# A change to a kernel

A Trainium2 kernel in Tile for eight cores. Each change is traced through the code before it is run; then its result is given, and at the end why.

## The inputs

From the reference program:

~~~python
kernel_name = 'mk_prb_d1_jaxref_r8_314585'
~~~

The reference program's inputs, by name, type and shape, before any split over the cores:

~~~text
L0_attn_x: bfloat16 [4, 1024, 256]
L0_attn_W_kvd: bfloat16 [256, 64]
L0_attn_b_kvd: bfloat16 [64]
L0_attn_W_ku: bfloat16 [64, 2048]
L0_attn_b_ku: bfloat16 [2048]
L0_attn_W_vu: bfloat16 [64, 2048]
L0_attn_b_vu: bfloat16 [2048]
L0_attn_W_kr: bfloat16 [64, 1024]
L0_attn_b_kr: bfloat16 [1024]
L0_attn_W_qd: bfloat16 [256, 192]
L0_attn_b_qd: bfloat16 [192]
L0_attn_W_qu: bfloat16 [192, 2048]
L0_attn_b_qu: bfloat16 [2048]
L0_attn_W_qr: bfloat16 [192, 1024]
L0_attn_b_qr: bfloat16 [1024]
L0_attn_W_o: bfloat16 [2048, 256]
L0_attn_b_o: bfloat16 [256]
L0_ffn_weight: bfloat16 [256, 256]
L0_ffn_bias: bfloat16 [256]
~~~

## The kernel

This version passes the check below. Lines that stand in the diff are not repeated here, as marked.

~~~python
import numpy as np
import concourse.bass as bass
import concourse.tile as tile
from concourse import mybir
F32 = mybir.dt.float32
F16 = mybir.dt.float16
BF = mybir.dt.bfloat16
I32 = mybir.dt.int32
ACT = mybir.ActivationFunctionType
ALU = mybir.AluOpType
AX = mybir.AxisListType
PSUM = bass.MemoryType.PSUM
ALL = [list(range(8))]
def input_shard_spec():
    hb = "hbm"
    return {
        "L0_attn_x": (("core_a", "core_b"), None, None),
        "L0_attn_W_ku": (None, hb),
        "L0_attn_b_ku": (hb,),
        "L0_attn_W_vu": (None, hb),
        "L0_attn_b_vu": (hb,),
        "L0_attn_W_kr": (None, hb),
        "L0_attn_b_kr": (hb,),
        "L0_attn_W_qu": (None, hb),
        "L0_attn_b_qu": (hb,),
        "L0_attn_W_qr": (None, hb),
        "L0_attn_b_qr": (hb,),
        "L0_attn_W_o": (hb, None),
    }
def _tables():
    inv = 1.0 / 10000.0 ** (np.arange(0, 64, 2) / 64.0)
    ang = inv[:, None] * np.arange(1024)[None, :]
    c, s = np.cos(ang), np.sin(ang)
    cos = np.concatenate([c, c, c, c], 0).astype(np.float16)
    sin = np.concatenate([-s, s, -s, s], 0).astype(np.float16)
    return np.stack([cos, sin], 1)
def kernel(tc, ins, outs):
    nc = tc.nc
    g = lambda n: ins["L0_attn_" + n]
    out = outs[0]
    sc = float(1.0 / np.sqrt(192.0))
    ET = mybir.EngineType
    tabs_d = nc.inline_tensor(_tables(), name="ropetab")
    eye = np.eye(128, dtype=np.float16)
    idp_d = nc.inline_tensor(np.stack([eye, eye[np.arange(128) ^ 32]], 1), name="idp")
    with (
        tc.tile_pool(name="cst", bufs=1) as cst,
        tc.tile_pool(name="wrk", bufs=2) as wrk,
# ... lines 49 to 59 stand in the diff
        wcat = cst.tile([128, 2, 256], BF, name="wcat")
        wkv = cst.tile([128, 1024], BF, name="wkv")
        wqua = cst.tile([128, 1024], BF, name="wqua")
        wqub = cst.tile([64, 1024], BF, name="wqub")
        brow = cst.tile([26, 128], BF, name="brow")
        wq1 = cst.tile([128, 512], BF, name="wq1")
        wq2 = cst.tile([128, 512], BF, name="wq2")
        wkr = cst.tile([128, 512], BF, name="wkr")
        tabs = cst.tile([128, 2, 1024], F16, name="tabs")
        wo = cst.tile([128, 8, 256], BF, name="wo")
        wf = cst.tile([128, 2, 256], BF, name="wf")
        bo = cst.tile([128, 2, 256], BF, name="bo")
        row = lambda ap, p=128: ap.rearrange("(t p) -> t p", p=p)
        S_.dma_start(xt[0][:, 0:2, :], xr[:, 0:2, :])
        A_.dma_start(xt[0][:, 2:4, :], xr[:, 2:4, :])
        A_.dma_start(idp[:], idp_d[:, :, :])
        A_.preload_act_table(ACT.Sqrt)
        S_.dma_start(wqua[:], g("W_qu")[0:128, :])
        S_.dma_start(wkv[0:64, :], g("W_ku")[:, :])
        S_.dma_start(wkv[64:128, :], g("W_vu")[:, :])
        S_.dma_start(wcat[:, :, 0:192], g("W_qd").rearrange("(k p) c -> p k c", p=128))
        S_.dma_start(wcat[:, :, 192:256], g("W_kvd").rearrange("(k p) c -> p k c", p=128))
        S_.dma_start(wqub[:], g("W_qu")[128:192, :])
        G_.dma_start(brow[16:17, :], row(g("b_qd")[0:128]))
        G_.dma_start(brow[17:18, 0:64], row(g("b_qd")[128:192], 64))
        G_.dma_start(brow[17:18, 64:128], row(g("b_kvd"), 64))
        G_.dma_start(brow[0:8, :], row(g("b_qu")))
        G_.dma_start(brow[8:12, :], row(g("b_qr")))
        G_.dma_start(brow[12:16, :], row(g("b_kr")))
        G_.dma_start(brow[18:26, :], row(g("b_vu")))
        S_.dma_start(wkr[64:128, :], g("W_kr")[:, :])
        S_.dma_start(wq1[:], g("W_qr")[0:128, :])
        S_.dma_start(wq2[0:64, :], g("W_qr")[128:192, :])
        S_.dma_start(tabs[:, :, 0:512], tabs_d[:, :, 0:512])
        S_.dma_start(xt[1][:], xr[:, 4:8, :])
        S_.dma_start(tabs[:, :, 512:1024], tabs_d[:, :, 512:1024])
        id16 = idp[:, 0, :]
        perm = idp[:, 1, :]
        idb = cst.tile([128, 128], BF, name="idb")
        cmask = cst.tile([128, 128], BF, name="cmask")
        mhalf = cst.tile([128, 4], F32, name="mhalf")
        a1 = cst.tile([128, 4, 2, 64], F16, name="a1")
        a2 = cst.tile([128, 4, 2, 64], F16, name="a2")
        xnT = [cst.tile([128, 2, 512], F16, name=f"xnT{h}") for h in range(2)]
        m0 = [cst.tile([128, 512], F16, name=f"m0_{h}") for h in range(2)]
        m1 = [cst.tile([128, 512], F16, name=f"m1_{h}") for h in range(2)]
        KQ = [cst.tile([128, 8, 2, 512], F16, name=f"KQ{h}") for h in range(2)]
        Vt = [cst.tile([128, 4, 65], F16, name=f"Vt{h}") for h in range(2)]
        bT = cst.tile([128, 26], F32, name="bT")
        bTh = cst.tile([128, 26], BF, name="bTh")
        bqr = cst.tile([128, 4], F32, name="bqr")
        wkvT = cst.tile([128, 8, 128], BF, name="wkvT")
        wquTa = cst.tile([128, 8, 128], BF, name="wquTa")
        wquTb = cst.tile([128, 8, 64], BF, name="wquTb")
        lb = cst.tile([128, 4], F32, name="lb")
        Mt = cst.tile([128, 4, 256], F16, name="Mt")
        bwT = cst.tile([128, 2, 256], F16, name="bwT")
        bsum = cst.tile([128, 256], F32, name="bsum")
        bias2 = cst.tile([128, 256], F32, name="bias2")
        xb = [cst.tile([128, 4, 256], F32, name=f"xb{h}") for h in range(2)]
        a1v = a1[:].rearrange("p t e k -> p t (e k)")
        a2v = a2[:].rearrange("p t e k -> p t (e k)")
        eps = cst.tile([128, 1], F32, name="eps")
        V_.memset(eps[:], 1e-5)
        V_.memset(mhalf[:], -0.5)
        V_.memset(wq2[64:128, :].bitcast(F32), 0.0)
        V_.memset(wkr[0:64, :].bitcast(F32), 0.0)
        V_.memset(a2[64:128].rearrange("p a b c -> p (a b c)").bitcast(F32), 0.0)
        V_.memset(cmask[:], 0.0)
        for h in range(2):
            V_.memset(Vt[h][:, :, 64:65], 1.0)
        class LN:
            def __init__(s, h):
                s.h = h
            def stats(s, lo, hi):
                if lo == 0:
                    s.st = wrk.tile([128, 4, 6], F32, name="st")
                for t in range(lo, hi):
                    V_.bn_stats(s.st[:, t, :], xt[s.h][:, t, :])
            def rstd(s):
                s.mv = wrk.tile([128, 4, 2], F32, name="mv")
                for t in range(4):
                    V_.bn_aggr(s.mv[:, t, :], s.st[:, t, :])
                ve = wrk.tile([128, 4], F32, name="ve")
                s.rs = wrk.tile([128, 4], F32, name="rs")
                if s.h == 0:
                    A_.activation(ve[:], s.mv[:, :, 1], ACT.Sqrt, bias=eps[:])
                    V_.reciprocal(s.rs[:], ve[:])
                    A_.preload_act_table(ACT.Exp)
                    return
                V_.tensor_scalar_add(ve[:], s.mv[:, :, 1], 1e-5)
                G_.tensor_tensor(s.rs[:], ve[:], mhalf[:], op=ALU.pow)
            def scale(s, eng):
                s.xn = wrk.tile([128, 4, 256], F16, name="xn")
                for t in range(4):
# ... lines 155 to 228 stand in the diff
                    T_.matmul(pw[:, j, :], perm, s.r[:, j, :], start=True, stop=True)
# ... lines 230 to 236 stand in the diff
                if direct:
                    V_.tensor_add(e, s.rc[0:64], s.w[0:64])
                    eng.tensor_add(o, s.rc[64:128], s.w[64:128])
                else:
                    ra = wrk.tile([128, 2, 512], F16, name="ra")
                    eng.tensor_add(ra[:], s.rc[:], s.w[:])
# ... lines 243 to 259 stand in the diff
        bwn = cst.tile([128, 2, 256], F16, name="bwn")
        def ffnw():
            al = cst.tile([128, 2], F32, name="al")
            V_.tensor_reduce(al[:], wf[:], axis=AX.X, op=ALU.add, apply_absolute_value=True)
            V_.tensor_scalar_mul(al[:], al[:], 1.0 / 512.0)
            V_.tensor_scalar(bwn[:], wf[:], 0.0, 2.0, op0=ALU.is_ge, op1=ALU.mult)
# ... lines 266 to 277 stand in the diff
        class Unit:
            def __init__(s, *parts):
                s.parts, s.nh, s.n, o = [], 0, 0, 0
                for i, heads in parts:
                    heads = list(heads)
                    nk = 128 * (i + 1)
                    st = 512 if i == 2 else nk
                    s.parts.append((i, heads, o, st, nk, s.nh, s.n))
                    o += st * len(heads)
                    s.nh += len(heads)
# ... lines 288 to 294 stand in the diff
                        q = KQ[hf][:, h, 1, ii * 128:(ii + 1) * 128]
                        for c in range(hf + 1):
                            n = min(512, nk - c * 512)
                            T_.matmul(s.S[:, o + c * 512:o + c * 512 + n], q, KQ[c][:, h, 0, 0:n],
                                      start=True, stop=(c != hf))
                        T_.matmul(s.S[:, o + i * 128:o + nk], idb[:], cmask[:], start=False, stop=True)
                        o += st
            def rowmax(s):
                s.nm = wrk.tile([128, 8], F32, name="nm", bufs=4)
                for i, heads, o, st, nk, e0, b0 in s.parts:
                    n = len(heads)
                    v = s.S[:, o:o + n * st].rearrange("p (e k) -> p e k", k=st)[:, :, 0:nk]
                    V_.tensor_reduce(s.nm[:, e0:e0 + n], v, axis=AX.X, op=ALU.max, negate=True)
            def exp(s):
                s.P = pp.tile([128, 8, 128], F16, name="P")
                for i, heads, o, st, nk, e0, b0 in s.parts:
                    for e in range(len(heads)):
# ... lines 312 to 320 stand in the diff
                        T_.transpose(Tp[:, b, :], s.P[:, b, :], id16)
            def copy(s):
                s.PT = pp.tile([128, 8, 128], F16, name="PT")
                for (Tp, lo, hi), f in zip(s.Tp, (V_.tensor_copy, A_.copy)):
                    f(s.PT[:, lo:hi, :], Tp[:, lo:hi, :])
            def pv(s, ctx, c0):
                for i, heads, o, st, nk, e0, b0 in s.parts:
                    for e in range(len(heads)):
                        for b in range(i + 1):
                            T_.matmul(ctx[:, c0, :], s.PT[:, b0 + b, :], Vt[b // 4][:, b % 4, :],
                                      start=(b == 0), stop=(b == i))
                        c0, b0 = c0 + 1, b0 + i + 1
        def norm(ctx, dsts):
            lo, hi = dsts[0][0], dsts[-1][1]
            rl = wrk.tile([128, 4], F32, name="rl", bufs=4)
            V_.reciprocal(rl[:, lo:hi], ctx[:, lo:hi, 64])
            def mul():
                for a, b, dst in dsts:
                    V_.tensor_mul(dst, ctx[:, a:b, 0:64],
                                  rl[:, a:b].unsqueeze(2).broadcast_to([128, b - a, 64]))
            return mul
# ... lines 342 to 373 stand in the diff
                i, cc = s.i, s.cc
                cc.wait_inc(cc.sems[i], 16, acquire=[every[i][:]])
                o = wrk.tile([128, 4, 256], BF, name="o")
                ev = every[i][:].rearrange("p (b e) c -> p b e c", e=2)
                dst = out[:, i * 128:(i + 1) * 128, :].rearrange("b p c -> p b c")
                for eng, q, lo, hi in ((V_, S_, 0, 2), (V_, A_, 2, 4)) if last else ((G_, S_, 0, 4),):
                    eng.tensor_add(o[:, lo:hi], ev[:, lo:hi, 0, :], ev[:, lo:hi, 1, :])
                    q.dma_start(dst[:, lo:hi], o[:, lo:hi])
        def body(cc):
            L0, L1 = LN(0), LN(1)
            L0.stats(0, 4)
            L0.rstd()
            V_.tensor_copy(idb[:], id16)
            G_.affine_select(cmask[:], cmask[:], pattern=[[-1, 128]], compare_op=ALU.is_ge,
                             fill=-1.0e9, base=0, channel_multiplier=1)
            G_.dma_start(wo[:], g("W_o").rearrange("(h d) c -> d h c", d=128))
            G_.dma_start(wf[:], ins["L0_ffn_weight"].rearrange("(t p) c -> p t c", p=128))
            G_.dma_start(bo[:, 0, :], g("b_o")[:].partition_broadcast(128))
            G_.dma_start(bo[:, 1, :], ins["L0_ffn_bias"][:].partition_broadcast(128))
            G_.tensor_add(bsum[:], bo[:, 0, :], bo[:, 1, :])
            def wtr(src, dst, n, p):
                p = p.bitcast(BF)[:, 0:8 * n].rearrange("p (h k) -> p h k", k=n)
                for h in range(8):
                    T_.transpose(p[:, h, :], src[:, h * 128:(h + 1) * 128], idb[0:n, 0:n])
                A_.copy(dst[:], p)
            L0.scale(V_)
# ... lines 400 to 415 stand in the diff
                T_.matmul(pa[0:64, 1, h // 2, 1 - h % 2, :], wquTb[:, h, :], wkvT[:, h, 0:64], start=True, stop=True)
            for h in range(8):
                e = 1 - h % 2
                T_.matmul(pl[e * 64:(e + 1) * 64, h // 2:h // 2 + 1], wkvT[:, h, 0:64], bTh[:, h:h + 1],
# ... lines 420 to 554 stand in the diff
~~~

## The check

Each version is built for the chip and then run in the instruction-level simulator with its race detector on. The run must end, and the outputs must be finite and agree with the reference within bounds. A version can fail by a data race, a semaphore race, a deadlock, NaN or inf, wrong values, a read of memory that it has not written, or a refusal by the build. The simulator fills memory that was never written with NaN and refuses most reads of bytes that still belong to an earlier tile. Tile gives a tile its slot at its first write; tiles of one tag take their slots in the order in which the code first writes them, while other ready work may be reordered; a deadlock over slots is found when the kernel is built.

## Change 1, to the kernel above

~~~diff
--- before.py
+++ after.py
@@ -49,11 +49,21 @@
         tc.tile_pool(name="pp", bufs=3) as pp,
         tc.tile_pool(name="psS", bufs=1, space=PSUM) as psS,
         tc.tile_pool(name="psT", bufs=1, space=PSUM) as psT,
-        tc.tile_pool(name="psM", bufs=2, space=PSUM) as psM,
+        tc.tile_pool(name="psM", bufs=1, space=PSUM) as psM,
         tc.tile_pool(name="psC", bufs=1, space=PSUM) as psC,
     ):
         S_, A_, V_, G_, T_ = nc.sync, nc.scalar, nc.vector, nc.gpsimd, nc.tensor
         SS = [psS.tile([128, 1024], F32, name=f"S{j}") for j in range(2)]
+        SS.append(psM.tile([128, 1024], F32, name="S2"))
+        cz = psC.tile([128, 512], F32, name="cz")
+        ring = [0]
+        def mb():
+            ring[0] ^= 1
+            return SS[2][:, ring[0] * 512:ring[0] * 512 + 512]
+        def v3(ap, k, dt=F32):
+            return ap.bitcast(dt).rearrange("p (b k) -> p b k", k=k)
+        def c4(n=4):
+            return v3(cz[:, 0:65 * n], 65)
         xr = g("x")[0].rearrange("(t p) c -> p t c", p=128)
         xt = [cst.tile([128, 4, 256], BF, name=f"xt{h}") for h in range(2)]
         idp = cst.tile([128, 2, 128], F16, name="idpt")
@@ -155,74 +165,69 @@
                     eng.tensor_scalar(s.xn[:, t, :], xt[s.h][:, t, :], s.mv[:, t, 0:1], s.rs[:, t:t + 1],
                                      op0=ALU.subtract, op1=ALU.mult)
             def tr(s):
-                px = psM.tile([128, 2, 512], F16, name="M")
+                px = v3(mb(), 512, F16)
                 for t in range(4):
                     for k in range(2):
                         T_.transpose(px[:, k, t * 128:(t + 1) * 128], s.xn[:, t, k * 128:(k + 1) * 128], id16)
-                V_.tensor_copy(xnT[s.h][:], px[:])
-        def proj(h, m, pool, nm):
-            pq = pool.tile([128, 512], F32, name=nm)
+                V_.tensor_copy(xnT[s.h][:], px)
+        def proj(h, m):
+            pq = mb()
             for k in range(2):
-                T_.matmul(pq[:], wcat[:, k, m * 128:(m + 1) * 128], xnT[h][:, k, :], start=(k == 0), stop=(k == 1))
-            def post():
-                if m == 0:
-                    A_.activation(m0[h][:], pq[:], ACT.Identity, bias=bT[:, 16:17])
-                    return
+                T_.matmul(pq, wcat[:, k, m * 128:(m + 1) * 128], xnT[h][:, k, :], start=(k == 0), stop=(k == 1))
+            if m == 1:
                 if h == 0:
-                    V_.tensor_scalar_add(m1[h][:], pq[:], bT[:, 17:18])
+                    V_.tensor_scalar_add(m1[h][:], pq, bT[:, 17:18])
                 else:
-                    A_.activation(m1[h][:], pq[:], ACT.Identity, bias=bT[:, 17:18])
+                    A_.activation(m1[h][:], pq, ACT.Identity, bias=bT[:, 17:18])
                 KTv = KQ[h][:, :, 0, :].rearrange("p (t e) s -> p t e s", e=2)
                 src = m1[h][64:128, :].unsqueeze(1).broadcast_to([64, 4, 512])
                 S_.dma_start(KTv[64:128, :, 0, :], src)
                 S_.dma_start(KTv[0:64, :, 1, :], src)
-            return post
-        def vals(h, pool, nm):
-            pv = pool.tile([128, 4, 128], F16, name=nm)
+            else:
+                A_.activation(m0[h][:], pq, ACT.Identity, bias=bT[:, 16:17])
+        def vals(h, b):
+            pv = v3(b[:, 0:256], 128, F16)
             for b in range(4):
                 T_.transpose(pv[:, b, :], m1[h][:, b * 128:(b + 1) * 128], id16)
-            return lambda: V_.tensor_copy(Vt[h][:, :, 0:64], pv[:, :, 64:128])
+            V_.tensor_copy(Vt[h][:, :, 0:64], pv[:, :, 64:128])
         class Prep:
             def __init__(s, h, t):
                 s.h, s.t = h, t
                 s.cs = slice(t * 128, (t + 1) * 128)
                 tb = tabs[:, :, h * 512:(h + 1) * 512].unsqueeze(2).broadcast_to([128, 2, 2, 512])
                 s.cos, s.sin = tb[:, 0], tb[:, 1]
-            def key(s, pool, nm):
+            def key(s):
                 s.r = wrk.tile([128, 2, 512], F16, name="raw", bufs=4)
-                p = pool.tile([128, 512], F32, name=nm)
-                T_.matmul(p[:], wkr[:, s.cs], m1[s.h][:], start=True, stop=True)
-                return lambda: A_.activation(s.r[:, 0, :], p[:], ACT.Identity, bias=bT[:, 12 + s.t:13 + s.t])
-            def qry(s, pool, nm, first=False):
-                p = pool.tile([128, 512], F32, name=nm)
-                T_.matmul(p[:], wq1[:, s.cs], m0[s.h][:], start=True, stop=False)
-                T_.matmul(p[:], wq2[:, s.cs], m1[s.h][:], start=False, stop=True)
+                p = mb()
+                T_.matmul(p, wkr[:, s.cs], m1[s.h][:], start=True, stop=True)
+                A_.activation(s.r[:, 0, :], p, ACT.Identity, bias=bT[:, 12 + s.t:13 + s.t])
+            def qry(s, first=False):
+                p = mb()
+                T_.matmul(p, wq1[:, s.cs], m0[s.h][:], start=True, stop=False)
+                T_.matmul(p, wq2[:, s.cs], m1[s.h][:], start=False, stop=True)
+                if first:
+                    V_.tensor_scalar(s.r[:, 1, :], p, sc, bqr[:, s.t:s.t + 1], op0=ALU.mult, op1=ALU.add)
+                else:
+                    A_.activation(s.r[:, 1, :], p, ACT.Identity, bias=bqr[:, s.t:s.t + 1], scale=sc)
                 s.w = wrk.tile([128, 2, 512], F16, name="sw", bufs=4)
                 s.rc = wrk.tile([128, 2, 512], F16, name="rc", bufs=4)
-                def post():
-                    if first:
-                        V_.tensor_scalar(s.r[:, 1, :], p[:], sc, bqr[:, s.t:s.t + 1], op0=ALU.mult, op1=ALU.add)
-                        return
-                    A_.activation(s.r[:, 1, :], p[:], ACT.Identity, bias=bqr[:, s.t:s.t + 1], scale=sc)
+                if not first:
                     for a, b in ((0, 32), (32, 0), (64, 96), (96, 64)):
                         S_.dma_start(s.w[a:a + 32], s.r[b:b + 32])
                     G_.tensor_mul(s.rc[:], s.r[:], s.cos)
-                return post
-            def lat(s, direct, pool, nm):
-                pl = pool.tile([128, 512], F32, name=nm)
-                T_.matmul(pl[:], a1v[:, s.t], m0[s.h][:], start=True, stop=False)
-                T_.matmul(pl[:], a2v[:, s.t], m1[s.h][:], start=False, stop=True)
+            def lat(s, direct):
+                pl = mb()
+                T_.matmul(pl, a1v[:, s.t], m0[s.h][:], start=True, stop=False)
+                T_.matmul(pl, a2v[:, s.t], m1[s.h][:], start=False, stop=True)
                 o, e = KQ[s.h][0:64, 2 * s.t + 1, 1, :], KQ[s.h][64:128, 2 * s.t, 1, :]
-                def post():
-                    if direct:
-                        A_.activation(e, pl[64:128], ACT.Identity, bias=lb[64:128, s.t:s.t + 1], scale=sc)
-                        A_.activation(o, pl[0:64], ACT.Identity, bias=lb[0:64, s.t:s.t + 1], scale=sc)
-                    else:
-                        tmp = wrk.tile([128, 512], F16, name="lat")
-                        A_.activation(tmp[:], pl[:], ACT.Identity, bias=lb[:, s.t:s.t + 1], scale=sc)
-                        S_.dma_start(o, tmp[0:64])
-                        S_.dma_start(e, tmp[64:128])
-                return post
+                if direct:
+                    A_.activation(e, pl[64:128], ACT.Identity, bias=lb[64:128, s.t:s.t + 1], scale=sc)
+                    A_.activation(o, pl[0:64], ACT.Identity, bias=lb[0:64, s.t:s.t + 1], scale=sc)
+                else:
+                    tmp = wrk.tile([128, 512], F16, name="lat")
+                    A_.activation(tmp[:], pl, ACT.Identity, bias=lb[:, s.t:s.t + 1], scale=sc)
+                    S_.dma_start(o, tmp[0:64])
+                    S_.dma_start(e, tmp[64:128])
             def fast(s):
                 pw = SS[1][:].rearrange("p (j k) -> p j k", j=2)
                 for j in range(2):
@@ -230,7 +235,7 @@
                 V_.tensor_mul(s.rc[:], s.r[:], s.cos)
                 V_.tensor_mul(s.w[:], pw, s.sin)
             def rope(s, direct, eng):
-                eng.tensor_mul(s.w[:], s.w[:], s.sin)
+                V_.tensor_mul(s.w[:], s.w[:], s.sin)
                 s.add(direct, eng)
             def add(s, direct, eng):
                 e, o = KQ[s.h][0:64, 2 * s.t, :, :], KQ[s.h][64:128, 2 * s.t + 1, :, :]
@@ -243,17 +248,17 @@
                     S_.dma_start(e, ra[0:64])
                     S_.dma_start(o, ra[64:128])
         def outw(j):
-            pm = psM.tile([128, 2, 256], F32, name="M")
+            pm = v3(mb(), 256)
             for h in range(4 * j, 4 * j + 4):
                 t, e = h // 2 - 2 * j, h % 2
                 T_.matmul(pm[e * 64:(e + 1) * 64, t, :], wkvT[:, h, 64:128], wo[:, h, :], start=True, stop=True)
-            return lambda: A_.copy(Mt[:, 2 * j:2 * j + 2, :], pm[:])
+            A_.copy(Mt[:, 2 * j:2 * j + 2, :], pm)
         def outb():
-            pb = psM.tile([128, 256], F32, name="M")
+            pb = mb()[:, 0:256]
             for h in range(8):
-                T_.matmul(pb[:], bTh[:, 18 + h:19 + h].broadcast_to([128, 128]), wo[:, h, :],
+                T_.matmul(pb, bTh[:, 18 + h:19 + h].broadcast_to([128, 128]), wo[:, h, :],
                           start=(h == 0), stop=(h == 7))
-            return lambda: V_.scalar_tensor_tensor(bias2[:], pb[:], 2.0, bsum[:], op0=ALU.mult, op1=ALU.add)
+            V_.scalar_tensor_tensor(bias2[:], pb, 2.0, bsum[:], op0=ALU.mult, op1=ALU.add)
         def resid():
             for h in range(2):
                 G_.tensor_add(xb[h][:], xt[h][:], bias2[:].unsqueeze(1).broadcast_to([128, 4, 256]))
@@ -266,12 +271,11 @@
             for t in range(2):
                 V_.tensor_scalar(bwn[:, t, :], bwn[:, t, :], 1.0, al[:, t:t + 1], op0=ALU.subtract, op1=ALU.mult)
         def ffnt():
-            p = psM.tile([128, 2, 256], F16, name="M")
+            p = v3(mb()[:, 0:256], 256, F16)
             for k in range(2):
                 for t in range(2):
                     T_.transpose(p[:, k, t * 128:(t + 1) * 128], bwn[:, t, k * 128:(k + 1) * 128], id16)
-            return lambda: V_.tensor_copy(bwT[:], p[:])
-        base = cst.tile([128, 8, 256], F32, name="base")
+            V_.tensor_copy(bwT[:], p)
         every = [cst.tile([128, 8, 256], BF, name=f"ev{i}") for i in range(8)]
         mine = [cst.tile([128, 256], BF, name=f"mi{i}") for i in range(8)]
         cn = [cst.tile([128, 8, 64], F16, name=f"cn{i}") for i in range(8)]
@@ -288,7 +292,7 @@
                     s.n += (i + 1) * len(heads)
                 s.i, s.heads = s.parts[0][0], s.parts[0][1]
             def scores(s):
-                s.S = SS[s.k % 2]
+                s.S = SS[s.k % s.mod]
                 for i, heads, o, st, nk, e0, b0 in s.parts:
                     hf, ii = i // 4, i % 4
                     for h in heads:
@@ -312,9 +316,9 @@
                         A_.activation(s.P[:, b0:b0 + i + 1, :].rearrange("p b k -> p (b k)"), s.S[:, o:o + nk],
                                       ACT.Exp, bias=s.nm[:, e0 + e:e0 + e + 1])
                         o, b0 = o + st, b0 + i + 1
-            def tr(s, tiles):
+            def tr(s, split, tiles):
                 tiles = [t() for t in tiles]
-                m = (s.n + 1) // 2
+                m = (s.n + 1) // 2 if split else 5 * s.n // 8
                 s.Tp = [(tiles[0], 0, m), (tiles[-1], m, s.n)]
                 for Tp, lo, hi in s.Tp:
                     for b in range(lo, hi):
@@ -342,32 +346,25 @@
         class Out:
             def __init__(s, cc, i):
                 s.cc, s.i, s.hf, s.ii = cc, i, i // 4, i % 4
-                s.cnf = cn[i][:].rearrange("p h k -> p (h k)")
-            def pre1(s):
-                s.ps = psM.tile([128, 512], F32, name="M")
-                pt = s.ps[:, 256:512].bitcast(F16).rearrange("p (t k) -> p t k", k=128)
-                for t in range(3):
-                    T_.transpose(pt[:, t, :], s.cnf[:, t * 128:(t + 1) * 128], id16)
-                s.cT = wrk.tile([128, 4, 128], F16, name="cT")
-                A_.copy(s.cT[:, 0:3, :], pt[:, 0:3, :])
-            def pre2(s):
-                po = s.ps[:, 0:256]
+            po = cz[:, 256:512]
+            def ffn(s):
                 for k in range(2):
-                    T_.matmul(po, xnT[s.hf][:, k, s.ii * 128:(s.ii + 1) * 128], bwT[:, k, :],
+                    T_.matmul(s.po, xnT[s.hf][:, k, s.ii * 128:(s.ii + 1) * 128], bwT[:, k, :],
                               start=(k == 0), stop=False)
-                for t in range(3):
-                    T_.matmul(po, s.cT[:, t, :], Mt[:, t, :], start=False, stop=(t == 2))
-                V_.scalar_tensor_tensor(base[:, s.i, :], xb[s.hf][:, s.ii, :], 0.5, po, op0=ALU.mult, op1=ALU.add)
-            def tr(s, tile=None):
-                pt = tile() if tile else psM.tile([128, 8, 128], F16, name="M")[:]
-                T_.transpose(pt[:, 0, :], s.cnf[:, 384:512], id16)
-                s.c3 = wrk.tile([128, 128], F16, name="c3")
-                V_.tensor_copy(s.c3[:], pt[:, 0, :])
+            def tr(s, lo=0, hi=4, tile=None, eng=None):
+                pt = tile() if tile else v3(s.po, 128, F16)
+                cnf = cn[s.i][:].rearrange("p h k -> p (h k)")
+                for t in range(lo, hi):
+                    T_.transpose(pt[:, t, :], cnf[:, t * 128:(t + 1) * 128], id16)
+                if lo == 0:
+                    s.cT = wrk.tile([128, 4, 128], F16, name="cT")
+                (eng or A_.copy)(s.cT[:, lo:hi, :], pt[:, lo:hi, :])
+            def mm(s, lo=0, hi=4):
+                for t in range(lo, hi):
+                    T_.matmul(s.po, s.cT[:, t, :], Mt[:, t, :], start=False, stop=(t == 3))
             def send(s):
                 i, cc = s.i, s.cc
-                po = psM.tile([128, 256], F32, name="M")
-                T_.matmul(po[:], s.c3[:], Mt[:, 3, :], start=True, stop=True)
-                V_.tensor_add(mine[i][:], base[:, i, :], po[:])
+                V_.scalar_tensor_tensor(mine[i][:], xb[s.hf][:, s.ii, :], 0.5, s.po, op0=ALU.mult, op1=ALU.add)
                 cc.remote_dma_broadcast_einops(every[i][:], mine[i][:], remote_sem=cc.sems[i],
                                                repeat="R p f -> S p R f")
             def fin(s, last=False):
@@ -400,16 +397,16 @@
             L0.tr()
             wtr(wqua, wquTa, 128, SS[0][:, 0:512])
             wtr(wkv, wkvT, 128, SS[1][:, 0:512])
-            p = psC.tile([128, 26], BF, name="ctx")
-            T_.transpose(p[:], brow[:], idb[0:26, 0:26])
-            V_.tensor_copy(bT[:], p[:])
+            p = cz[:, 0:13].bitcast(BF)
+            T_.transpose(p, brow[:], idb[0:26, 0:26])
+            V_.tensor_copy(bT[:], p)
             V_.tensor_copy(bTh[:], bT[:])
             V_.tensor_scalar_mul(bqr[:], bT[:, 8:12], sc)
-            proj(0, 1, psM, "M")()
-            proj(0, 0, psM, "M")()
+            proj(0, 1)
+            proj(0, 0)
             wtr(wqub, wquTb, 64, SS[1][:, 512:1024])
             pa = SS[0][:].rearrange("p (j t e k) -> p j t e k", j=2, t=4, e=2)
-            pl = psC.tile([128, 4], F32, name="ctx")
+            pl = cz[:, 16:20]
             for h in range(8):
                 T_.matmul(pa[:, 0, h // 2, 1 - h % 2, :], wquTa[:, h, :], wkvT[:, h, 0:64], start=True, stop=True)
             for h in range(8):
@@ -420,135 +417,130 @@
                           start=True, stop=True)
             pr = {(h, t): Prep(h, t) for h in range(2) for t in range(4)}
             q = pr[0, 0]
-            q.key(psM, "M")()
-            V_.tensor_scalar_mul(lb[:], pl[:], sc)
-            q.qry(psM, "M", first=True)()
+            q.key()
+            V_.tensor_scalar_mul(lb[:], pl, sc)
+            q.qry(first=True)
             A_.copy(a1[:], pa[:, 0])
             A_.copy(a2[0:64], pa[0:64, 1])
             q.fast()
-            q.lat(True, psM, "M")()
+            q.lat(True)
             q2 = pr[0, 1]
-            q2.key(psM, "M")()
-            q2.qry(psM, "M")()
+            q2.key()
+            q2.qry()
             q.add(True, V_)
             L1.stats(0, 4)
-            units, groups = [], {}
-            def put(us, per):
-                for a in range(0, len(us), per):
-                    g_ = list(range(len(units), len(units) + per))
-                    units.extend(us[a:a + per])
-                    for k in g_:
-                        groups[k] = g_
-            def half0(t):
+            units = []
+            for t in range(4):
                 hs = [2 * t, 2 * t + 1]
-                put([Unit((3, hs)), Unit((2, hs)), Unit((1, hs), (0, hs))], 1)
-            def half1(t, per):
-                put([Unit((i, [h])) for i in (7, 6, 5, 4) for h in (2 * t, 2 * t + 1)], per)
-            half0(0)
-            half0(1)
-            half0(2)
-            half1(0, 4)
-            half1(1, 4)
-            half1(2, 4)
-            half0(3)
-            half1(3, 2)
+                units += [Unit((3, hs)), Unit((2, hs)), Unit((1, hs), (0, hs))]
+            n1 = len(units)
+            K0 = n1 + 2
+            order = (5, 6, 7, 4)
+            for i, hs in ((5, (0, 1, 2, 3)), (6, (0, 1, 2, 3)), (5, (4, 5, 6, 7)), (6, (4, 5, 6, 7)),
+                          (7, range(8)), (4, range(8))):
+                units += [Unit((i, [h])) for h in hs]
             N = len(units)
             for k in range(N):
-                units[k].k = k
-            done = {i: max(k for k in range(N) if any(p[0] == i for p in units[k].parts)) for i in range(8)}
-            pdone = {i: max(k for k in range(N - 11) if any(p[0] == i for p in units[k].parts)) for i in range(8)}
-            M = (psM, "M")
-            K = lambda h, t: (lambda: pr[h, t].key(*M))
-            Q = lambda h, t: (lambda: pr[h, t].qry(*M))
-            L = lambda h, t: (lambda: pr[h, t].lat(False, *M))
+                units[k].k, units[k].mod = k, 2 if k < n1 else 3
+            done = {i: max(k for k in range(N) if units[k].i == i) for i in order}
+            xy, zz, pe = [], {}, {}
+            K = lambda h, t: (lambda: pr[h, t].key())
+            Q = lambda h, t: (lambda: pr[h, t].qry())
+            L = lambda h, t: (lambda: pr[h, t].lat(False))
             R = lambda h, t, d, e: (lambda: pr[h, t].rope(d, e))
-            xx = {0: K(0, 2), 1: L(0, 2), 2: lambda: proj(1, 0, *M), 3: Q(1, 0), 4: lambda: vals(1, *M)}
-            yy = {0: Q(0, 2), 1: lambda: proj(1, 1, *M), 2: K(1, 0), 3: L(1, 0)}
-            zz = {0: [R(0, 1, True, V_)], 2: [R(0, 2, True, V_)], 5: [R(1, 0, False, V_)], 7: [ffnw],
-                  11: [R(1, 1, False, G_)], 13: [resid], 18: [R(1, 2, False, G_)], 22: [R(0, 3, False, G_)],
-                  27: [R(1, 3, False, G_)]}
+            P = lambda h, t: [K(h, t), Q(h, t), L(h, t)]
+            xy += P(0, 2) + [lambda: proj(1, 1), lambda: proj(1, 0)] + P(0, 3)
+            xy += [lambda: vals(1, mb()), lambda: outw(0)] + P(1, 0) + P(1, 1) + [lambda: outw(1), outb, ffnt]
+            xy += P(1, 2) + P(1, 3)
+            zz = {0: [R(0, 1, True, V_)], 1: [R(0, 2, False, V_)], 4: [R(0, 3, False, V_)], 6: [ffnw],
+                  7: [R(1, 0, False, V_)], 9: [R(1, 1, False, V_)], 12: [R(1, 2, False, G_)],
+                  14: [R(1, 3, False, G_), resid]}
             pe = {1: [L1.tr]}
-            late = {6: K(1, 1), 7: Q(1, 1), 8: L(1, 1), 9: lambda: outw(0), 10: lambda: outw(1), 11: outb, 12: ffnt,
-                    13: K(1, 2), 14: Q(1, 2), 15: L(1, 2), 17: K(0, 3), 18: Q(0, 3), 19: L(0, 3),
-                    22: K(1, 3), 23: Q(1, 3), 24: L(1, 3)}
             outs_ = {i: Out(cc, i) for i in range(8)}
             def at(n, f):
                 zz.setdefault(n, []).append(f)
             for j, i in enumerate((3, 2, 1, 0)):
-                at(16 + 4 * j, outs_[i].pre1)
-                at(17 + 4 * j, outs_[i].pre2)
-            for i in (7, 6, 5, 4):
-                b = pdone[i] // 4 * 4 + 5
-                b = {7: 30, 6: 32, 5: 34, 4: 35}[i]
-                at(b, outs_[i].pre1)
-                at(b + 1, outs_[i].pre2)
-            for i in (3, 2, 1, 0, 7, 6, 5):
                 o = outs_[i]
-                b = done[i] + 1 + (i == 0)
+                at(15 + 2 * j, o.tr)
+                at(16 + 2 * j, o.ffn)
+                at(16 + 2 * j, o.mm)
+                at(16 + 2 * j, o.send)
+                at(18 + 2 * j, lambda o=o: o.fin())
+            o = outs_[order[-1]]
+            for i in order[:-1]:
+                o = outs_[i]
+                b = done[i] + 2
                 at(b, o.tr)
+                at(b + 1, o.ffn)
+                at(b + 1, o.mm)
                 at(b + 1, o.send)
                 at(b + 3, lambda o=o: o.fin())
-            ctxs = {}
-            TT = [lambda: psT.tile([128, 8, 128], F16, name="T")[:], lambda: psM.tile([128, 8, 128], F16, name="M")[:]]
-            bank = lambda j, b: (lambda: SS[j % 2][:, b * 512:(b + 1) * 512].bitcast(F16).rearrange(
-                "p (b k) -> p b k", k=128))
+            o = outs_[order[-1]]
+            TT = lambda: psT.tile([128, 8, 128], F16, name="T")[:]
+            bank = lambda j, b: (lambda: v3(SS[j % 3][:, b * 512:(b + 1) * 512], 128, F16))
             def finish(k):
-                u, g_ = units[k], groups[k]
-                if k == g_[0]:
-                    ctxs[0] = psC.tile([128, 4, 65], F32, name="ctx")
-                ctx = ctxs[0]
-                u.pv(ctx, k - g_[0])
-                if len(g_) == 1:
-                    return norm(ctx, [(e0, e0 + len(hs), cn[i][:, hs[0]:hs[0] + len(hs), :])
-                                      for i, hs, o, st, nk, e0, b0 in u.parts])
-                if k >= N - 2:
-                    h = u.heads[0]
-                    return norm(ctx, [(k - g_[0], k - g_[0] + 1, cn[u.i][:, h:h + 1, :])])
-                if k == g_[-1]:
-                    return norm(ctx, [(a, a + 2, cn[units[g_[a]].i][:, u.heads[0] - 1:u.heads[0] + 1, :])
-                                      for a in range(0, len(g_), 2)])
-                return lambda: None
+                u = units[k]
+                if k < n1:
+                    ctx = c4()
+                    u.pv(ctx, 0)
+                    return lambda: norm(ctx, [(e0, e0 + len(hs), cn[i][:, hs[0]:hs[0] + len(hs), :])
+                                              for i, hs, o, st, nk, e0, b0 in u.parts])
+                h, ctx = u.heads[0], c4(2)
+                u.pv(ctx, h % 2)
+                lo, hi = {N - 2: (0, 1), N - 1: (1, 2)}.get(k, (0, 2 if h % 2 else 0))
+                if hi:
+                    return lambda: norm(ctx, [(lo, hi, cn[u.i][:, h // 2 * 2 + lo:h // 2 * 2 + hi, :])])
+                return lambda: (lambda: None)
             units[0].scores()
             units[0].rowmax()
             units[1].scores()
             L1.rstd()
             units[1].rowmax()
-            vals(0, psC, "ctx")()
-            q2.lat(False, psM, "M")()
+            vals(0, cz)
+            q2.lat(False)
             units[0].exp()
-            L1.scale(V_)
-            post = None
-            for k in range(N - 1):
+            L1.scale(G_)
+            nop = lambda: (lambda: None)
+            for k in range(K0):
                 units[k + 1].exp()
-                if post:
-                    post()
-                if k + 2 < N:
-                    units[k + 2].scores()
-                    units[k + 2].rowmax()
-                if k in xx:
-                    xx[k]()()
-                mul = finish(k - 1) if k else (lambda: None)
+                units[k + 2].scores()
+                units[k + 2].rowmax()
+                if xy:
+                    xy.pop(0)()
+                mul = (finish(k - 1) if k else nop)()
                 for f in pe.get(k, []):
                     f()
-                units[k].tr(TT)
+                units[k].tr(k >= n1, [TT])
                 units[k].copy()
                 mul()
-                if k in yy:
-                    yy[k]()()
-                post = late[k]() if k in late else None
+                if xy:
+                    xy.pop(0)()
                 for f in zz.get(k, []):
                     f()
-            o = outs_[units[-1].i]
-            units[N - 1].tr([bank(N, 0), bank(N, 1)])
+            assert not xy
+            units[K0 + 2].scores()
+            for k in range(K0, N - 1):
+                units[k + 1].exp()
+                units[k].tr(True, [TT])
+                if k + 2 < N:
+                    units[k + 2].rowmax()
+                if k + 3 < N:
+                    units[k + 3].scores()
+                nrm = finish(k - 1)
+                units[k].copy()
+                nrm()()
+                for f in zz.get(k, []):
+                    f()
+            units[N - 1].tr(True, [bank(N, 0), bank(N, 1)])
             units[N - 1].copy()
-            finish(N - 2)()
-            finish(N - 1)()
-            o.tr(bank(N - 1, 0))
+            finish(N - 2)()()
+            o.tr(0, 3, lambda: psT.tile([128, 4, 128], F16, name="T")[:])
+            finish(N - 1)()()
+            o.tr(3, 4, bank(N - 2, 0), V_.tensor_copy)
+            o.ffn()
+            o.mm(0, 4)
             o.send()
-            for n in range(N - 1, N + 4):
-                for f in zz.get(n, []):
-                    f()
             o.fin(True)
         with tc.collective(replica_groups=ALL, shared_outs=[e[:] for e in every], sems=8) as cc:
-            with tc.manual_schedule(engines={ET.PE, ET.Activation, ET.DVE, ET.Pool}):
+            with tc.manual_schedule(engines={ET.PE, ET.Activation, ET.DVE}):
                 body(cc)
~~~

### Trace

1. The diff, in order.
- psM drops to one buffer. `SS.append(psM.tile([128, 1024]...))` makes S2, and `cz` is one psC bank. `mb()` alternates the two banks of S2.
- `proj`, `vals`, `key`, `qry`, `lat`, `outw`, `outb`, `ffnt` and `LN.tr` write `mb()` (or `cz`) and evacuate at once.
- `rope` multiplies on V_.
- `scores` uses `SS[s.k % s.mod]`. `tr` gains `split`.
- `Out` loses `base` and works in `po = cz[:, 256:512]`.
- `body` has new unit order, an `xy` list, loops 0..13 and 14..42, and a new tail. `L1.scale` moves to G_.
- Pool leaves the manual schedule.

2. PSUM space. S0, S1 and S2 take 2 banks each, `cz` 1 and T 1. That is 8 banks, exactly the eight of 2 KiB that the Trainium skill's PSUM page gives. The removal of `base` frees 8 KiB per partition of SBUF.

3. View shapes. `v3(mb(), 512, F16)` is 512 words, or 1024 halves, as 2x512. `v3(b[:, 0:256], 128, F16)` is 4x128. `cz[:, 0:13].bitcast(BF)` is 26 columns, matching `brow`. `v3(s.po, 128, F16)` is 4x128. All match their uses. GpSimd gets no PSUM operand: `L1.scale(G_)` reads `xt`, `mv` and `rs`, and `fin` adds `every`, all SBUF.

4. Does `c4()` overlap `po`? Four slots of 65 reach column 259, and `po` begins at 256. Four-slot contexts belong to units below n1 = 12, the last finished at k=12. `po` is first written by `o.tr` at k=15, and from unit 12 on `c4(2)` ends at column 129. No overlap in time.

5. Can a `start=True` in `pv` break an open group in `po`? The PSUM page says that such a start clears the bits of the whole bank in the written quadrants. `ffn` leaves its group open, but `at(16 + 2 * j, ...)` queues `ffn`, `mm` and `send` one after another, as does `b + 1` for blocks 5, 6 and 7. PE is in the manual schedule and no `pv` stands between them. In the tail, `finish(N - 1)()()` precedes `o.ffn()`. Each `pv` slot is itself closed before the next start, and its data remains. The shared bank is sound.

6. Readiness of keys and queries, by hand. `xy` has P(0,2)=3, two proj=5, P(0,3)=8, vals and outw(0)=10, P(1,0)=13, P(1,1)=16, outw(1), outb, ffnt=19, P(1,2)=22, P(1,3)=25. Two pops per trip put P(0,3) at k=2..3 with its rope at 4, and unit 9 is scored at k=7. P(1,0) runs at k=5..6 with rope 7, and unit 12 is scored at k=10. P(1,1) ends at k=7 with rope 9, and unit 14 is scored at k=12. P(1,2) ends at k=10 with rope 12, and unit 20 is scored at k=17. `L1.tr` at k=1 stands before the second pop, which is `proj(1, 1)`. Every producer precedes its reader.

7. Does S2 serve two owners at once? Units 12 and up have mod 3, so unit 14 takes 14 % 3 = 2, which is S2. It is scored in the first loop, at k=12: `units[k + 2].scores()`. The `mb()` users must be finished by then. Trips k=0..11 pop 24 items, and the 25th is `L(1, 3)`. At k=12 the order is exp(13), scores(14), rowmax(14), then `if xy:` / `xy.pop(0)()`. So `pr[1,3].lat` runs `pl = mb()` and `T_.matmul(pl, a1v..., start=True...)` into S2 after unit 14's scores are there and before `units[14].exp()` at k=13.

8. Which half, and does unit 14 use it? `mb()` calls before the loop are L0.tr, two proj, key, qry, lat, key, qry and the second lat, making 9. In the loop there are 25 items plus L1.tr, so the last call is number 35. `ring[0] ^= 1` gives 1 on odd calls, hence columns 512..1023. Unit 14 is `Unit((5, [2]))` with nk = 768, so its keys 512..767, including the diagonal block with `cmask` at 640..767, sit in those columns. They are overwritten.

9. Does anything restore them? `scores` is called once per unit. `assert not xy` only checks that the list is empty, which it is. Dependencies keep rowmax(14), then lat's matmul, then lat's activation, then exp(14), all in written order, so there is no race, only a wrong operand. P for block 5, head 2 becomes `exp(pl - max)` over 256 keys, without the causal mask. It flows through `pv`, which also forms the denominator, into `cn[5][:, 2:4, :]` and `mine[5]`. This happens on every core and every schedule.

10. How large is the effect? It is one head of eight in one row block of eight, diluted by the residual. `pl` holds queries before `scale=sc`, finite values. With moderate weights the exponent is finite; inf would need a score excess above about 11 for F16. The input scales and bounds are not printed.

11. The remaining S2 and S0/S1 rotation. Unit 15 is in S0, where unit 12 was exponentiated at k=11. Unit 16 is in S1, where 13 was done at k=12. Unit 17 goes to S2 after exp(14). In the tail, `bank(N, ...)` is S2, whose last user is unit 41; `bank(N - 2, 0)` is S0, unit 42, already exponentiated. No other clobber.

12. T slots. `tr` with `[TT]` makes one tile, and `tiles[0]` and `tiles[-1]` are the same bank, read by V_ and A_. Tile serializes engine pairs on a bank. Each copy follows its transposes, so the next T gets its slot. The final `o.tr(0, 3, ...)` needs heads 0..5 only, and `o.tr(3, 4, ...)` follows both last norms.

13. Collective order. `fin` for a block stands two trips after its `send`; the last `fin(True)` follows the last `send`. The printed lines show no cycle, although Pool is now left to the scheduler.

14. Weighing. Space, views, accumulation groups and readiness hold. The one certain fault is step 7: the 25th item lands in S2 over unit 14's live scores. It is ordered and most likely finite, so wrong values are forecast. The doubt is whether the bounds are loose enough to hide one head of one block.

Verdict before the run: it gives wrong values (chance of passing: 36 in 100).

### Result

The version produced NaN or inf.

~~~text
concourse.bass_interp.WorkerFailure: Worker process crashed during simulation: 1 (exit code 1), 2 (exit code 1), 3 (exit code 1), 4 (exit code 1), 5 (exit code 1), 6 (exit code 1), 7 (exit code 1), 8 (exit code 1)
Worker 1 raised bass_rust.NonfiniteError: rl_1108 has 2112 nonfinite elements, 12.890625%
(The other workers' errors are in this exception's `raised`, and on stderr.)
~~~

## Trying a fix

Steps 7 to 9 found it: `L(1, 3)` overwrites unit 14's keys 512..767 in S2. Worker 1's `rl_1108` fits a [128, 2, 64] broadcast: 16384 elements, 2112 being 33 rows times 64. There the denominator likely underflowed to zero: the old maximum was kept, its score lost.

~~~diff
--- before.py
+++ after.py
@@ -504,8 +504,8 @@
             for k in range(K0):
                 units[k + 1].exp()
+                if xy:
+                    xy.pop(0)()
                 units[k + 2].scores()
                 units[k + 2].rowmax()
-                if xy:
-                    xy.pop(0)()
                 mul = (finish(k - 1) if k else nop)()
                 for f in pe.get(k, []):
~~~

At k=12 the 25th item now fills and evacuates S2 before `units[14].scores()`, and no item is left afterwards. The first pop of each trip only moves ahead of scores; `proj(1, 1)` remains a second pop after `L1.tr`, and `mb()` keeps its alternation. No space is added. The remaining risk is a fault later in the run, in the collective or the free Pool schedule, which the stop at `rl_1108` may have hidden. Chance of passing: 84 in 100.

The patched version passed the check.

The run confirms that `L(1, 3)` ahead of unit 14's scores is enough; the zero sums behind `rl_1108` stay inferred, and the patched version was not run on a chip. The patch cures the fault and keeps the change. It gives up the order of scores before item in trips 0 to 11 too, where scores use S0 and S1 and only k=12 needed the move.

## Why change 1 failed

The rule comes from the code: one buffer with two live uses. Accesses to `SS[2]` are kept in written order, but nothing there knows that a score is still wanted when `mb()` hands out the same columns. Before the change, `psM` had its own two buffers, apart from `SS`, so no scratch item could reach live scores.

On a chip (not run) the same ordered overwrite would corrupt block 5, head 2, so the harm is real and not a checker's objection.

The trace in hindsight. Steps 7 and 8 reached the overwrite correctly, and their counts hold. Step 10 went wrong. It looked for a nonfinite value only upwards: "inf would need a score excess above about 11 for F16". It assumed that the row sum stays positive.

The printed order leaves another path. A row whose maximum lay in keys 512..767 no longer contains the entry that made `exp` equal 1. With `P` in F16, exponents below about -17 vanish, and `V_.reciprocal(rl[:, lo:hi], ctx[:, lo:hi, 64])` has no guard against a zero sum. Step 9 even wrote `exp(pl - max)` without drawing this.

Step 14's "most likely finite" rests on that gap. How many rows underflow depends on the inputs, but the path to inf was visible.

To carry over. When scratch space and a score buffer share a PSUM tile, count the last scratch item against the first score written there. If scores change after their maximum is taken, test for a zero softmax denominator as well as for overflow.
